# A change to a kernel

A Trainium2 kernel in Tile for eight cores. Each change is traced through the code before it is run; then its result is given, and at the end why.

## The kernel

This version passes the check below.

~~~python
import numpy as np
import ml_dtypes
import concourse.bass as bass
import concourse.tile as tile
from concourse import mybir
from concourse.libnrt import PhysicalAddress, get_dma_mask_from_physical, logical_to_physical_core_id
BF = mybir.dt.bfloat16
F16 = mybir.dt.float16
F32 = mybir.dt.float32
ACTF = mybir.ActivationFunctionType
OP = mybir.AluOpType
AX = mybir.AxisListType
NEG = -1.0e30
MROW = 11
MSC = 64.0
def input_shard_spec():
    return {"L0_attn_x": (("core_a", "core_b", "hbm"), None, None)}
def _bc(ap, axis, n):
    shape = list(ap.shape)
    shape[axis] = n
    return ap.broadcast_to(shape)
def _consts():
    ident = np.eye(128)
    mask = np.where(np.arange(128)[None, :] > np.arange(128)[:, None], NEG, 0.0)
    jt = np.zeros((128, 256))
    for p in range(128):
        if p % 32 in (8, 9, 10):
            jt[p] = np.arange(256)
        if p % 32 == MROW:
            jt[p] = MSC
    start = 2.0 ** (-(2.0 ** (-(4 - 3))))
    slopes = [np.float32(start * start**i) for i in range(16)]
    al = np.zeros((128, 4), np.float32)
    for g in range(4):
        for r in range(4):
            s = np.float32(slopes[4 * g + r])
            for k in range(3):
                part = np.float32(s.astype(ml_dtypes.bfloat16))
                al[32 * r + 8 + k, g] = -part
                s = np.float32(s - part)
    rank = np.tile(8.0 - np.arange(8), (128, 1))
    return (
        np.concatenate([ident, al, rank], axis=1).astype(ml_dtypes.bfloat16),
        np.concatenate([jt, mask, mask.T], axis=1).astype(ml_dtypes.bfloat16),
    )
def kernel(tc, ins, outs):
    nc = tc.nc
    x_d = ins["L0_attn_x"]
    out = outs[0]
    ca_np, cb_np = _consts()
    ca_d = nc.inline_tensor(ca_np, name="ca")
    cb_d = nc.inline_tensor(cb_np, name="cb")
    with (
        tc.sbuf_pool(name="s", bufs=1) as s,
        tc.sbuf_pool(name="w", bufs=2) as w,
        tc.psum_pool(name="pa", bufs=2) as pa,
        tc.psum_pool(name="pf", bufs=2) as pf,
        tc.psum_pool(name="py", bufs=1) as py,
        tc.psum_pool(name="pm", bufs=1) as pm,
    ):
        x = s.tile([128, 2, 2, 128], BF, name="x")
        ca = s.tile([128, 140], BF, name="ca")
        cb = s.tile([128, 512], BF, name="cb")
        la = s.tile([128, 3, 32], BF, name="la")
        lb = s.tile([128, 128], BF, name="lb")
        wqkv = s.tile([128, 3, 128], BF, name="wqkv")
        wp = s.tile([128, 128], BF, name="wp")
        wr = s.tile([128, 8], BF, name="wr")
        br = s.tile([128, 8], BF, name="br")
        b1 = s.tile([8, 512], BF, name="b1")
        b2 = s.tile([8, 128], BF, name="b2")
        w1 = s.tile([128, 8, 512], BF, name="w1")
        w2 = s.tile([128, 8, 4, 128], BF, name="w2")
        nc.vector.memset(la[:], 0.0)
        nc.sync.dma_start(out=x[:], in_=x_d[:, :, :].rearrange("b (p c) d -> p b c d", c=2))
        nc.scalar.dma_start(out=ca[:], in_=ca_d[:, :])
        for i, n in enumerate("qkv"):
            nc.gpsimd.dma_start(out=la[:, i, 0:8], in_=ins["L0_attn_A" + n][:, :])
            (nc.scalar, nc.scalar, nc.gpsimd)[i].dma_start(out=lb[32 * i : 32 * i + 8, :], in_=ins["L0_attn_B" + n][:, :])
            nc.sync.dma_start(out=wqkv[:, i], in_=ins["L0_attn_W" + n][:, :])
        nc.sync.dma_start(out=wr[:], in_=ins["L0_ffn_Wr"][:, :])
        nc.sync.dma_start(out=cb[:], in_=cb_d[:, :])
        nc.gpsimd.dma_start(out=br[:], in_=_bc(ins["L0_ffn_br"][:].unsqueeze(0), 0, 128))
        nc.sync.dma_start(out=b1[:], in_=ins["L0_ffn_b1"][:, :])
        for h in range(2):
            es = slice(4 * h, 4 * h + 4)
            nc.sync.dma_start(out=w1[:, es], in_=ins["L0_ffn_W1"][es].rearrange("e d h -> d e h"))
            nc.sync.dma_start(out=w2[:, es], in_=ins["L0_ffn_W2"][es].rearrange("e (p c) d -> p e c d", c=4))
        nc.sync.dma_start(out=b2[:], in_=ins["L0_ffn_b2"][:, :])
        nc.sync.dma_start(out=wp[:], in_=ins["L0_attn_Wp"][:, :])
        ident = ca[:, 0:128]
        alb = ca[:, 128:132]
        rank = ca[:, 132:140]
        jt = cb[:, 0:256]
        mask2 = _bc(cb[:, 256:384].unsqueeze(1), 1, 2)
        maskT2 = _bc(cb[:, 384:512].unsqueeze(1), 1, 2)
        tiny = s.tile([128, 4], F32, name="tiny")
        mhalf = s.tile([128, 4], F32, name="mhalf")
        wz = s.tile([128, 512], BF, name="wz")
        nc.vector.memset(tiny[:], 1.0)
        nc.vector.memset(wz[:], 0.0)
        tiny3 = s.tile([128, 4], F32, name="tiny3")
        nc.scalar.activation(tiny3[:], tiny[:], ACTF.Exp)
        nc.gpsimd.memset(mhalf[:], -0.5)
        psel = s.tile([128, 16, 32], BF, name="psel")
        nc.gpsimd.memset(psel[:], 0.0)
        ones = s.tile([128, 128], BF, name="ones")
        nc.gpsimd.memset(ones[:], 1.0)
        tiny2 = s.tile([128, 4], F32, name="tiny2")
        nc.gpsimd.tensor_tensor(tiny2[:], tiny[:], mhalf[:], OP.pow)
        nc.gpsimd.tensor_copy(psel[:, :, 0:8], ident.rearrange("p (h d) -> p h d", d=8))
        psel = psel[:].rearrange("p h d -> p (h d)")
        pz = py.tile([128, 512], F32, name="pz", tag="y")
        for _ in range(10):
            nc.tensor.matmul(pz[:], wz[:, 0:128], wz[:], start=True, stop=True)
        st = s.tile([128, 4, 6], F32, name="st")
        mv = s.tile([128, 4, 2], F32, name="mv")
        rstd = s.tile([128, 4], F32, name="rstd")
        xn = s.tile([128, 4, 128], F16, name="xn")
        xc = x[:].rearrange("p b c d -> p (b c) d")
        for c in range(4):
            nc.vector.bn_stats(st[:, c], xc[:, c])
        for c in range(4):
            nc.vector.bn_aggr(mv[:, c], st[:, c])
        ve = s.tile([128, 4], F32, name="ve")
        nc.vector.tensor_scalar(ve[:], mv[:, :, 1], 1e-5, None, OP.add)
        nc.gpsimd.tensor_tensor(rstd[:], ve[:], mhalf[:], OP.pow)
        nmr = s.tile([128, 2], F32, name="nmr")
        nc.vector.scalar_tensor_tensor(nmr[:], mv[:, 2:4, 0], -1.0, rstd[:, 2:4], OP.mult, OP.mult)
        for c in range(2):
            nc.vector.tensor_scalar(xn[:, c], xc[:, c], mv[:, c, 0:1], rstd[:, c : c + 1], OP.subtract, OP.mult)
            nc.scalar.activation(
                xn[:, c + 2], xc[:, c + 2], ACTF.Identity, bias=nmr[:, c : c + 1], scale=rstd[:, c + 2 : c + 3]
            )
        al = s.tile([128, 4], F32, name="al")
        nc.vector.tensor_copy(al[:], alb)
        xT = s.tile([128, 4, 128], BF, name="xT")
        pt = pf.tile([128, 4, 128], BF, name="pt", tag="f")
        for c in range(4):
            nc.tensor.transpose(pt[:, c], xc[:, c], ident)
        nc.scalar.copy(xT[:], pt[:])
        aT = s.tile([96, 128], BF, name="aT")
        ps = pf.tile([96, 128], BF, name="paT", tag="f")
        nc.tensor.transpose(ps[:], la[:].rearrange("p n r -> p (n r)"), ident)
        nc.scalar.activation(aT[:], ps[:], ACTF.Copy, scale=2.0)
        pab = pa.tile([128, 2, 512], F32, name="pab", tag="a")
        pav = pm.tile([128, 128], F32, name="pav", tag="m")
        for i in range(3):
            dst = pab[:, i, 0:128] if i < 2 else pav[:]
            nc.tensor.matmul(dst, aT[32 * i : 32 * i + 8, :], lb[32 * i : 32 * i + 8, :], start=True, stop=True)
        we = s.tile([128, 3, 128], F16, name="we")
        nc.vector.tensor_tensor(we[:, 0:2], pab[:, :, 0:128], wqkv[:, 0:2], OP.add)
        nc.vector.tensor_tensor(we[:, 2], pav[:], wqkv[:, 2], OP.add)
        xnT = s.tile([128, 2, 256], F16, name="xnT")
        ptn = pm.tile([128, 2, 2, 128], F32, name="ptn", tag="m")
        for c in range(4):
            nc.tensor.matmul(ptn[:, c // 2, c % 2], xn[:, c], ident, start=True, stop=True)
        pw = pa.tile([128, 2, 512], F32, name="pw", tag="a")
        nc.tensor.matmul(pw[:, 0], we[:, 0], psel, start=True, stop=True)
        nc.tensor.matmul(pw[:, 1], we[:, 1], psel, start=True, stop=True)
        pwv = pf.tile([128, 128], F32, name="pwv", tag="f")
        nc.tensor.matmul(pwv[:], we[:, 2], ident, start=True, stop=True)
        wqT = s.tile([128, 512], F16, name="wqT")
        wkT = s.tile([128, 512], F16, name="wkT")
        wvT = s.tile([128, 128], F16, name="wvT")
        nc.scalar.activation(wqT[:], pw[:, 0], ACTF.Copy, scale=1.0 / np.sqrt(8.0))
        nc.scalar.copy(wkT[:], pw[:, 1])
        nc.scalar.copy(wvT[:], pwv[:])
        nc.scalar.copy(xnT[:, 0].rearrange("d (p c) -> d p c", c=2), ptn[:, 0].rearrange("d c p -> d p c"))
        nc.vector.tensor_copy(xnT[:, 1].rearrange("d (p c) -> d p c", c=2), ptn[:, 1].rearrange("d c p -> d p c"))
        xnT2 = xnT[:].rearrange("d b t -> d (b t)")
        qT, kT = [], []
        for g in range(4):
            ps = pa.tile([128, 2, 512], F32, name="pqk", tag="a")
            nc.tensor.matmul(ps[:, 0], wqT[:, g * 128 : g * 128 + 128], xnT2, start=True, stop=True)
            nc.tensor.matmul(ps[:, 1], wkT[:, g * 128 : g * 128 + 128], xnT2, start=True, stop=True)
            qg = s.tile([128, 2, 256], F16, name=f"qT{g}")
            nc.scalar.activation(qg[:].rearrange("p b t -> p (b t)"), ps[:, 0], ACTF.Identity, bias=al[:, g : g + 1])
            kg = s.tile([128, 2, 256], F16, name=f"kT{g}")
            nc.vector.tensor_tensor(
                kg[:], ps[:, 1].rearrange("p (b t) -> p b t", b=2), _bc(jt.unsqueeze(1), 1, 2), OP.add
            )
            qT.append(qg)
            kT.append(kg)
        nm = [s.tile([128, 4, 32], BF, name=f"nm{i}") for i in range(2)]
        mT = [s.tile([128, 128], F16, name=f"mT{i}") for i in range(8)]
        for i in range(2):
            nc.gpsimd.memset(nm[i][:], 0.0)
        prl = pm.tile([128, 5, 8], F32, name="prl", tag="m")
        for c in range(4):
            nc.tensor.matmul(prl[:, c], xT[:, c], wr[:], start=True, stop=True)
        nc.tensor.matmul(prl[:, 4], ones[:], wr[:], start=True, stop=True)
        lg = s.tile([128, 5, 8], F32, name="lg")
        nc.scalar.copy(lg[:], prl[:])
        lgc = s.tile([128, 4, 8], F32, name="lgc")
        nc.gpsimd.tensor_tensor(lgc[:], _bc(mv[:, :, 0:1], 2, 8), _bc(lg[:, 4:5], 1, 4), OP.mult)
        nc.gpsimd.tensor_tensor(lgc[:], lg[:, 0:4], lgc[:], OP.subtract)
        nc.gpsimd.tensor_tensor(lgc[:], lgc[:], _bc(rstd[:].unsqueeze(2), 2, 8), OP.mult)
        nc.gpsimd.tensor_tensor(lgc[:], lgc[:], _bc(br[:].unsqueeze(1), 1, 4), OP.add)
        lmx = s.tile([128, 4], F32, name="lmx")
        nc.vector.tensor_reduce(lmx[:], lgc[:], axis=AX.X, op=OP.max)
        eqm = s.tile([128, 4, 8], F32, name="eqm")
        nc.vector.tensor_tensor(eqm[:], lgc[:], _bc(lmx[:].unsqueeze(2), 2, 8), OP.is_equal)
        nc.gpsimd.tensor_tensor(eqm[:], eqm[:], _bc(rank.unsqueeze(1), 1, 4), OP.mult)
        idx = s.tile([128, 4], BF, name="idx")
        nc.vector.tensor_reduce(idx[:], eqm[:], axis=AX.X, op=OP.max)
        pidx = pm.tile([128, 2, 2, 128], F32, name="pidx", tag="m")
        for c in range(4):
            nc.tensor.matmul(
                pidx[:, c // 2, c % 2], _bc(idx[:, c : c + 1], 1, 128), ident, start=True, stop=True
            )
        idxb = s.tile([128, 2, 256], BF, name="idxb")
        for b in range(2):
            nc.scalar.copy(idxb[:, b].rearrange("d (p c) -> d p c", c=2), pidx[:, b].rearrange("d c p -> d p c"))
        b1T = s.tile([128, 4, 8], F32, name="b1T")
        xm = s.tile([128, 8, 512], BF, name="xm")
        idxb2 = idxb[:].rearrange("d b t -> d (b t)")
        def ffn_bias():
            ps = pf.tile([128, 4, 8], F32, name="pb1", tag="f")
            b1v = b1[:].rearrange("e (p c) -> e p c", c=4)
            for c in range(4):
                nc.tensor.matmul(ps[:, c], b1v[:, :, c], ident[0:8, 0:8], start=True, stop=True)
            nc.scalar.copy(b1T[:], ps[:])
        def ffn_mask(e):
            mk = w.tile([128, 512], BF, name="mk")
            nc.vector.tensor_scalar(mk[:], idxb2, float(8 - e), None, OP.is_equal)
            nc.gpsimd.tensor_tensor(xm[:, e], mk[:], xnT2, OP.mult)
        v1 = s.tile([128, 4, 16, 9], F16, name="v1")
        nc.gpsimd.memset(v1[:], 1.0)
        def vproj():
            ps = pm.tile([128, 4, 128], F32, name="pv", tag="m")
            for c in range(4):
                nc.tensor.matmul(ps[:, c], xnT2[:, c * 128 : c * 128 + 128], wvT[:], start=True, stop=True)
            nc.scalar.copy(v1[:, :, :, 0:8], ps[:].rearrange("p c (h d) -> p c h d", d=8))
        wpT = s.tile([128, 128], BF, name="wpT")
        def wp_prep():
            ps = pf.tile([128, 128], BF, name="pwp", tag="f")
            nc.tensor.transpose(ps[:], wp[:], ident)
            nc.scalar.activation(wpT[:], ps[:], ACTF.Copy, scale=0.5)
        yT = py.tile([128, 512], F32, name="yT", tag="y")
        hq = []
        def ffn_up(n):
            e, c = divmod(n, 4)
            w1v = w1[:, e].rearrange("d (p c) -> d p c", c=4)
            ps = pf.tile([128, 512], F32, name="ph", tag="f")
            nc.tensor.matmul(ps[:], w1v[:, :, c], xm[:, e], start=True, stop=True)
            h = w.tile([128, 512], BF, name="h", bufs=4)
            if n % 5 < 3:
                nc.scalar.activation(h[:], ps[:], ACTF.Relu, bias=b1T[:, c, e : e + 1])
            else:
                nc.vector.tensor_scalar(h[:], ps[:], b1T[:, c, e : e + 1], 0.0, OP.add, OP.max)
            hq.append((e, c, h))
        def ffn_down():
            e, c, h = hq.pop(0)
            nc.tensor.matmul(yT[:], w2[:, e, c], h[:], start=(e == 0 and c == 0), stop=False)
            if e == 7 and c == 3:
                ob = _bc(ones[0:8, 0:1], 1, 512)
                nc.tensor.matmul(yT[:], b2[:], ob, start=False, stop=True)
        mx = [s.tile([128, 4, 4, 3], F32, name=f"mx{b}") for b in range(2)]
        def rows(n):
            b, g, rr = n // 8, (n // 2) % 4, n % 2
            return b, g, rr
        def s1(n):
            b, g, rr = rows(n)
            S = pa.tile([128, 2, 512], F32, name="S", tag="a")
            for k in range(2):
                r = 2 * rr + k
                q = qT[g][32 * r : 32 * r + MROW, b]
                kk = kT[g][32 * r : 32 * r + MROW, b]
                nc.tensor.matmul(S[:, k, 0:128], q[:, 0:128], kk[:, 0:128], start=True, stop=False, skip_group_check=True)
                nc.tensor.matmul(S[:, k, 128:384], q[:, 128:256], kk[:, 0:256], start=False, stop=False, skip_group_check=True)
            return S
        def diag(S, m):
            for k in range(2):
                dg = S[:, k].rearrange("p (n c) -> p n c", c=128)[:, 0:4:2]
                nc.tensor.matmul(dg, ident, m, start=False, stop=True, skip_group_check=True)
        def rowmax(n, S):
            b, g, rr = rows(n)
            diag(S, mask2)
            nc.vector.tensor_reduce(
                mx[b][:, g, 2 * rr : 2 * rr + 2, :],
                S[:, :, 0:384].rearrange("p k (n c) -> p k n c", c=128),
                axis=AX.X,
                op=OP.max,
            )
        def fold(b, g):
            i = 4 * b + g
            t = nm[i % 2]
            nc.vector.tensor_copy(t[:, :, 0], mx[b][:, g, :, 0])
            nc.vector.tensor_tensor(t[:, :, 1], mx[b][:, g, :, 1], mx[b][:, g, :, 2], OP.max)
            ps = pf.tile([128, 128], BF, name="pmT", tag="f")
            nc.tensor.transpose(ps[:], t[:].rearrange("p r i -> p (r i)"), ident)
            nc.scalar.activation(mT[i][:], ps[:], ACTF.Copy, scale=-1.0 / MSC)
            for q in range(2):
                nc.sync.dma_start(
                    out=qT[g][MROW : MROW + 97 : 32, b, 128 * q : 128 * q + 128], in_=mT[i][q : q + 97 : 32, :]
                )
        o = s.tile([128, 2, 2, 128], BF, name="o")
        oT = s.tile([128, 2, 256], BF, name="oT")
        pend = {}
        po = {}
        def s2(n):
            b, g, rr = rows(n)
            S = pa.tile([128, 2, 512], F32, name="S", tag="a")
            for k in range(2):
                r = 2 * rr + k
                q = qT[g][32 * r : 32 * r + MROW + 1, b]
                kk = kT[g][32 * r : 32 * r + MROW + 1, b]
                nc.tensor.matmul(S[:, k, 0:256], kk[:, 0:128], q[:, 0:256], start=True, stop=False, skip_group_check=True)
                nc.tensor.matmul(S[:, k, 256:384], kk[:, 128:256], q[:, 128:256], start=False, stop=False, skip_group_check=True)
            return S
        def probs(n, S):
            diag(S, maskT2)
            P = w.tile([128, 2, 384], F16, name="P", bufs=3)
            nc.scalar.activation(P[:], S[:, :, 0:384], ACTF.Exp)
            pend[n] = P
        def pv(n):
            b, g, rr = rows(n)
            P = pend.pop(n)
            if n % 8 == 0:
                po[b] = pm.tile([128, 2, 16, 9], F32, name="po", tag="m")
            p = po[b]
            for k in range(2):
                hh = 4 * g + 2 * rr + k
                nc.tensor.matmul(p[:, 0, hh], P[:, k, 0:128], v1[:, 2 * b, hh], start=True, stop=True, skip_group_check=True)
                nc.tensor.matmul(p[:, 1, hh], P[:, k, 128:256], v1[:, 2 * b, hh], start=True, stop=False, skip_group_check=True)
                nc.tensor.matmul(p[:, 1, hh], P[:, k, 256:384], v1[:, 2 * b + 1, hh], start=False, stop=True, skip_group_check=True)
        def norm(b):
            p = po[b]
            rc = w.tile([128, 2, 16], F32, name="rc")
            nc.vector.reciprocal(rc[:], p[:, :, :, 8])
            nc.vector.tensor_tensor(
                o[:, b].rearrange("p q (h d) -> p q h d", d=8), p[:, :, :, 0:8], _bc(rc[:].unsqueeze(3), 3, 8), OP.mult
            )
            pt = pf.tile([128, 2, 128], BF, name="poT", tag="f")
            for qb in range(2):
                nc.tensor.transpose(pt[:, qb], o[:, b, qb], ident)
            nc.vector.tensor_copy(oT[:, b], pt[:].rearrange("d q t -> d (q t)"))
        th = s.tile([128, 512], F32, name="th")
        gT = s.tile([128, 2, 256], BF, name="gT")
        gt = s.tile([128, 2, 2, 128], BF, name="gt")
        def gate():
            nc.scalar.activation(th[:], yT[:], ACTF.Tanh, scale=0.5)
            nc.vector.scalar_tensor_tensor(gT[:].rearrange("d b t -> d (b t)"), th[:], 1.0, yT[:], OP.add, OP.mult)
            pt = pf.tile([128, 2, 2, 128], BF, name="pgt", tag="f")
            for b in range(2):
                gv = gT[:, b].rearrange("d (p c) -> d p c", c=2)
                for c in range(2):
                    nc.tensor.transpose(pt[:, b, c], gv[:, :, c], ident)
            nc.vector.tensor_copy(gt[:], pt[:])
        res = s.tile([128, 2, 2, 128], BF, name="res")
        def final(b):
            ps = pf.tile([128, 2, 128], F32, name="pao", tag="f")
            ov = oT[:, b].rearrange("d (p c) -> d p c", c=2)
            for c in range(2):
                nc.tensor.matmul(ps[:, c], ov[:, :, c], wpT[:], start=True, stop=True)
            t = w.tile([128, 2, 128], F32, name="t")
            nc.vector.tensor_tensor(t[:], ps[:], gt[:, b], OP.mult)
            nc.vector.tensor_tensor(res[:, b], t[:], x[:, b], OP.add)
        every = [s.tile([128, 7, 256], BF, name=f"every{b}") for b in range(2)]
        def send(cc, b):
            for arm in tc.SwitchCoreId([mybir.EngineType.Pool], n=256):
                base = arm.logical - arm.logical % 8
                rank_ = arm.logical % 8
                phys0 = logical_to_physical_core_id(base, arm.node_id_4) % 128
                if rank_ == 0:
                    inc = 0
                    for r in range(1, 8):
                        ph = logical_to_physical_core_id(base + r, arm.node_id_4) % 128
                        inc += bin(get_dma_mask_from_physical(ph, phys0)).count("1")
                    if b == 0:
                        cc.wait_entry_barrier(synchronizes=[e[:] for e in every])
                    cc.wait_inc(cc.sems[b], inc, acquire=[every[b][:]])
                else:
                    me = int(arm) % 128
                    pa0 = PhysicalAddress.from_phys(phys0)
                    cc.remote_dma(
                        every[b][:, rank_ - 1],
                        res[:, b].rearrange("p c d -> p (c d)"),
                        remote_sem=cc.sems[b],
                        pid=pa0.pnc,
                        routing_id=pa0.rid,
                        dma_engine_mask=get_dma_mask_from_physical(me, phys0),
                    )
        SK = 5
        N = 16
        st_ = {"f": 0}
        ffn_bias()
        for e in range(8):
            ffn_mask(e)
        def up(k):
            for _ in range(k):
                if st_["f"] < 32:
                    ffn_up(st_["f"])
                    st_["f"] += 1
        def down(keep):
            while len(hq) > keep:
                ffn_down()
        for b in range(2):
            nc.gpsimd.memset(every[b][:], 0.0)
        with tc.collective(replica_groups=[list(range(8))], shared_outs=[e[:] for e in every], sems=2) as cc:
            with tc.manual_schedule(engines={mybir.EngineType.PE}):
                for i in range(N + SK + 1):
                    j = i - SK
                    Sa = s1(i) if i < N else None
                    Sb = s2(j) if 0 <= j < N else None
                    if Sa is not None:
                        rowmax(i, Sa)
                    if Sb is not None:
                        probs(j, Sb)
                    if i == 0:
                        vproj()
                    if i >= 1:
                        up(1)
                        down(2)
                        up(1)
                    if j - 1 >= 0:
                        pv(j - 1)
                        if j - 1 == 7:
                            norm(0)
                    down(2)
                    if 1 <= i < SK:
                        up(1)
                        down(2)
                    if st_["f"] == 32:
                        down(0)
                    if i < N and i % 2 == 1:
                        fold(i // 8, (i // 2) % 4)
                    if i == 2:
                        wp_prep()
                    if i == 15:
                        gate()
                        final(0)
                norm(1)
                final(1)
            for b in range(2):
                send(cc, b)
        orow = out[:, :, :].rearrange("b (p c) d -> p b (c d)", c=2)
        nc.sync.dma_start(out=orow[:, 0:1], in_=res[:, 0:1].rearrange("p b c d -> p b (c d)"))
        nc.sync.dma_start(out=orow[:, 2:16:2], in_=every[0][:])
        nc.scalar.dma_start(out=orow[:, 1:2], in_=res[:, 1:2].rearrange("p b c d -> p b (c d)"))
        nc.scalar.dma_start(out=orow[:, 3:9:2], in_=every[1][:, 0:3])
        nc.sync.dma_start(out=orow[:, 9:16:2], in_=every[1][:, 3:7])
~~~

## The check

Each version is built for the chip and then run in the instruction-level simulator with its race detector on. The run must end, and the outputs must be finite and agree with the reference within bounds. A version can fail by a data race, a semaphore race, a deadlock, NaN or inf, wrong values, a read of memory that it has not written, or a refusal by the build. The simulator fills memory that was never written with NaN and refuses most reads of bytes that still belong to an earlier tile. Tile gives a tile its slot at its first write; tiles of one tag take their slots in the order in which the code first writes them, while other ready work may be reordered; a deadlock over slots is found when the kernel is built.

## Change 1, to the kernel above

~~~diff
--- before.py
+++ after.py
@@ -75,9 +75,10 @@
         nc.sync.dma_start(out=x[:], in_=x_d[:, :, :].rearrange("b (p c) d -> p b c d", c=2))
         nc.scalar.dma_start(out=ca[:], in_=ca_d[:, :])
         for i, n in enumerate("qkv"):
-            nc.gpsimd.dma_start(out=la[:, i, 0:8], in_=ins["L0_attn_A" + n][:, :])
-            (nc.scalar, nc.scalar, nc.gpsimd)[i].dma_start(out=lb[32 * i : 32 * i + 8, :], in_=ins["L0_attn_B" + n][:, :])
-            nc.sync.dma_start(out=wqkv[:, i], in_=ins["L0_attn_W" + n][:, :])
+            (nc.sync, nc.sync, nc.scalar)[i].dma_start(out=la[:, i, 0:8], in_=ins["L0_attn_A" + n][:, :])
+            nc.gpsimd.dma_start(out=lb[32 * i : 32 * i + 8, :], in_=ins["L0_attn_B" + n][:, :])
+        for i, n in enumerate("qkv"):
+            (nc.scalar, nc.sync, nc.sync)[i].dma_start(out=wqkv[:, i], in_=ins["L0_attn_W" + n][:, :])
         nc.sync.dma_start(out=wr[:], in_=ins["L0_ffn_Wr"][:, :])
         nc.sync.dma_start(out=cb[:], in_=cb_d[:, :])
         nc.gpsimd.dma_start(out=br[:], in_=_bc(ins["L0_ffn_br"][:].unsqueeze(0), 0, 128))
@@ -97,21 +98,23 @@
         tiny = s.tile([128, 4], F32, name="tiny")
         mhalf = s.tile([128, 4], F32, name="mhalf")
         wz = s.tile([128, 512], BF, name="wz")
+        every = [s.tile([128, 7, 256], BF, name=f"every{b}") for b in range(2)]
         nc.vector.memset(tiny[:], 1.0)
         nc.vector.memset(wz[:], 0.0)
         tiny3 = s.tile([128, 4], F32, name="tiny3")
         nc.scalar.activation(tiny3[:], tiny[:], ACTF.Exp)
         nc.gpsimd.memset(mhalf[:], -0.5)
         psel = s.tile([128, 16, 32], BF, name="psel")
-        nc.gpsimd.memset(psel[:], 0.0)
+        nc.vector.memset(psel[:], 0.0)
+        nc.vector.memset(every[0][:], 0.0)
+        nc.vector.memset(every[1][:, 3:7], 0.0)
+        nc.gpsimd.memset(every[1][:, 0:3], 0.0)
         ones = s.tile([128, 128], BF, name="ones")
         nc.gpsimd.memset(ones[:], 1.0)
-        tiny2 = s.tile([128, 4], F32, name="tiny2")
-        nc.gpsimd.tensor_tensor(tiny2[:], tiny[:], mhalf[:], OP.pow)
         nc.gpsimd.tensor_copy(psel[:, :, 0:8], ident.rearrange("p (h d) -> p h d", d=8))
         psel = psel[:].rearrange("p h d -> p (h d)")
         pz = py.tile([128, 512], F32, name="pz", tag="y")
-        for _ in range(10):
+        for _ in range(6):
             nc.tensor.matmul(pz[:], wz[:, 0:128], wz[:], start=True, stop=True)
         st = s.tile([128, 4, 6], F32, name="st")
         mv = s.tile([128, 4, 2], F32, name="mv")
@@ -125,24 +128,22 @@
         ve = s.tile([128, 4], F32, name="ve")
         nc.vector.tensor_scalar(ve[:], mv[:, :, 1], 1e-5, None, OP.add)
         nc.gpsimd.tensor_tensor(rstd[:], ve[:], mhalf[:], OP.pow)
-        nmr = s.tile([128, 2], F32, name="nmr")
-        nc.vector.scalar_tensor_tensor(nmr[:], mv[:, 2:4, 0], -1.0, rstd[:, 2:4], OP.mult, OP.mult)
-        for c in range(2):
+        nmr = s.tile([128, 1], F32, name="nmr")
+        nc.vector.scalar_tensor_tensor(nmr[:], mv[:, 3:4, 0], -1.0, rstd[:, 3:4], OP.mult, OP.mult)
+        nc.scalar.activation(xn[:, 3], xc[:, 3], ACTF.Identity, bias=nmr[:], scale=rstd[:, 3:4])
+        for c in range(3):
             nc.vector.tensor_scalar(xn[:, c], xc[:, c], mv[:, c, 0:1], rstd[:, c : c + 1], OP.subtract, OP.mult)
-            nc.scalar.activation(
-                xn[:, c + 2], xc[:, c + 2], ACTF.Identity, bias=nmr[:, c : c + 1], scale=rstd[:, c + 2 : c + 3]
-            )
         al = s.tile([128, 4], F32, name="al")
         nc.vector.tensor_copy(al[:], alb)
-        xT = s.tile([128, 4, 128], BF, name="xT")
-        pt = pf.tile([128, 4, 128], BF, name="pt", tag="f")
-        for c in range(4):
-            nc.tensor.transpose(pt[:, c], xc[:, c], ident)
-        nc.scalar.copy(xT[:], pt[:])
         aT = s.tile([96, 128], BF, name="aT")
         ps = pf.tile([96, 128], BF, name="paT", tag="f")
         nc.tensor.transpose(ps[:], la[:].rearrange("p n r -> p (n r)"), ident)
         nc.scalar.activation(aT[:], ps[:], ACTF.Copy, scale=2.0)
+        xT = s.tile([128, 4, 128], BF, name="xT")
+        pt = pf.tile([128, 4, 128], BF, name="pt", tag="f")
+        for c in range(4):
+            nc.tensor.transpose(pt[:, c], xc[:, c], ident)
+        nc.scalar.copy(xT[:], pt[:])
         pab = pa.tile([128, 2, 512], F32, name="pab", tag="a")
         pav = pm.tile([128, 128], F32, name="pav", tag="m")
         for i in range(3):
@@ -288,6 +289,9 @@
             t = nm[i % 2]
             nc.vector.tensor_copy(t[:, :, 0], mx[b][:, g, :, 0])
             nc.vector.tensor_tensor(t[:, :, 1], mx[b][:, g, :, 1], mx[b][:, g, :, 2], OP.max)
+        def fold_b(b, g):
+            i = 4 * b + g
+            t = nm[i % 2]
             ps = pf.tile([128, 128], BF, name="pmT", tag="f")
             nc.tensor.transpose(ps[:], t[:].rearrange("p r i -> p (r i)"), ident)
             nc.scalar.activation(mT[i][:], ps[:], ACTF.Copy, scale=-1.0 / MSC)
@@ -332,6 +336,7 @@
             nc.vector.tensor_tensor(
                 o[:, b].rearrange("p q (h d) -> p q h d", d=8), p[:, :, :, 0:8], _bc(rc[:].unsqueeze(3), 3, 8), OP.mult
             )
+        def norm_b(b):
             pt = pf.tile([128, 2, 128], BF, name="poT", tag="f")
             for qb in range(2):
                 nc.tensor.transpose(pt[:, qb], o[:, b, qb], ident)
@@ -342,6 +347,7 @@
         def gate():
             nc.scalar.activation(th[:], yT[:], ACTF.Tanh, scale=0.5)
             nc.vector.scalar_tensor_tensor(gT[:].rearrange("d b t -> d (b t)"), th[:], 1.0, yT[:], OP.add, OP.mult)
+        def gate_b():
             pt = pf.tile([128, 2, 2, 128], BF, name="pgt", tag="f")
             for b in range(2):
                 gv = gT[:, b].rearrange("d (p c) -> d p c", c=2)
@@ -357,7 +363,6 @@
             t = w.tile([128, 2, 128], F32, name="t")
             nc.vector.tensor_tensor(t[:], ps[:], gt[:, b], OP.mult)
             nc.vector.tensor_tensor(res[:, b], t[:], x[:, b], OP.add)
-        every = [s.tile([128, 7, 256], BF, name=f"every{b}") for b in range(2)]
         def send(cc, b):
             for arm in tc.SwitchCoreId([mybir.EngineType.Pool], n=256):
                 base = arm.logical - arm.logical % 8
@@ -386,8 +391,6 @@
         N = 16
         st_ = {"f": 0}
         ffn_bias()
-        for e in range(8):
-            ffn_mask(e)
         def up(k):
             for _ in range(k):
                 if st_["f"] < 32:
@@ -396,42 +399,49 @@
         def down(keep):
             while len(hq) > keep:
                 ffn_down()
-        for b in range(2):
-            nc.gpsimd.memset(every[b][:], 0.0)
         with tc.collective(replica_groups=[list(range(8))], shared_outs=[e[:] for e in every], sems=2) as cc:
-            with tc.manual_schedule(engines={mybir.EngineType.PE}):
+            with tc.manual_schedule(engines={mybir.EngineType.PE, mybir.EngineType.Pool}):
+                for e in range(8):
+                    ffn_mask(e)
                 for i in range(N + SK + 1):
                     j = i - SK
                     Sa = s1(i) if i < N else None
                     Sb = s2(j) if 0 <= j < N else None
                     if Sa is not None:
                         rowmax(i, Sa)
+                        if i % 2 == 1:
+                            fold(i // 8, (i // 2) % 4)
                     if Sb is not None:
                         probs(j, Sb)
                     if i == 0:
                         vproj()
-                    if i >= 1:
+                    if i >= 2:
                         up(1)
                         down(2)
                         up(1)
+                    if i <= N and i >= 2 and i % 2 == 0:
+                        fold_b((i - 2) // 8, ((i - 2) // 2) % 4)
                     if j - 1 >= 0:
                         pv(j - 1)
                         if j - 1 == 7:
                             norm(0)
+                        if j - 1 == 8:
+                            norm_b(0)
                     down(2)
-                    if 1 <= i < SK:
+                    if 2 <= i < SK + 2:
                         up(1)
                         down(2)
                     if st_["f"] == 32:
                         down(0)
-                    if i < N and i % 2 == 1:
-                        fold(i // 8, (i // 2) % 4)
                     if i == 2:
                         wp_prep()
-                    if i == 15:
+                    if i == 16:
                         gate()
+                    if i == 17:
+                        gate_b()
                         final(0)
                 norm(1)
+                norm_b(1)
                 final(1)
             for b in range(2):
                 send(cc, b)
~~~

### Trace

1. The diff, hunk by hunk.
   - Loads: `la` moves to sync/sync/scalar, `lb` all to gpsimd, `wqkv` to scalar/sync/sync in a second loop.
   - Setup: `every` is allocated early. `psel`, `every[0]` and `every[1][:, 3:7]` are zeroed on vector, and `every[1][:, 0:3]` on gpsimd. `tiny2` and its pow are removed, and the warm-up matmuls drop from 10 to 6.
   - Norm: `nmr` becomes [128,1]. Chunk 3 goes on ScalarE, chunks 0 to 2 on VectorE.
   - `paT` and `pt` (both tag "f" of `pf`) swap order.
   - `fold`, `norm` and `gate` are each split, giving `fold_b`, `norm_b`, `gate_b`.
   - `ffn_mask` moves inside the collective and the manual schedule, which now also covers Pool.
   - Main loop: FFN work starts at i=2 with extra `up` for 2 <= i < 7; `fold` comes right after `rowmax`, `fold_b` at even i from 2 to 16; `norm_b(0)` at j-1=8; `gate` at i=16; `gate_b` and `final(0)` at i=17.

2. Loads. `la` is zeroed by `nc.vector.memset(la[:], 0.0)` before the DMAs overwrite columns 0:8 of each 32. Tile tracks the write-after-write across engines. Each byte of `lb` read, `lb[32 * i : 32 * i + 8, :]`, is written by a DMA, and no DMA casts. `wqkv` gets all three slices. Closed.

3. Zeroing. `every[1]` has 7 slots: 3:7 by vector and 0:3 by gpsimd, so all are covered. `psel` is zeroed on vector, then gpsimd copies `psel[:, :, 0:8]` from `ident`, a dependency Tile sees. `tiny2` had no other reader. `tiny` still feeds `tiny3`, and `mhalf` is still read by the `rstd` pow.

4. Does the moved zeroing still precede remote writes? The `every` memsets are traced before `tc.collective(... shared_outs=...)`, as before, and rank 0 runs `cc.wait_entry_barrier(synchronizes=[e[:] for e in every])` in `send(cc, 0)`. That call names both buffers, so the barrier's signal depends on the zeroing. Most of the zeroing moving to VectorE does not alter that: dependencies go by tile access. The remaining question is whether the `send` arms on Pool, outside the manual schedule, come after the manual Pool instructions. They follow in code, and `send(cc, b)` reads `res[:, b]`, which depends on `final(b)`.

5. Norm. `nmr` = -mean*rstd from `mv[:, 3:4, 0]` and `rstd[:, 3:4]`, both [128,1]. The activation on chunk 3 uses `bias=nmr[:]`, `scale=rstd[:, 3:4]`. Vector does c=0,1,2 with its own mean and rstd. All four `xn` chunks are written.

6. `paT`/`pt` order. `pf` has two slots of tag "f". Now paT is first, pt second, pwv third. paT is read by the `aT` copy, pt by the `xT` copy, and neither waits for a later "f" tile. Before the manual block the PE order is free apart from dependencies. Closed.

7. PSUM capacity. `pa` holds 2 tiles of [128,2,512] F32, 4 KiB each, so 4 banks; `pf` 2 banks; `py` 1; `pm` 1. The total is 8, unchanged.

8. Manual Pool order. Pool instructions within the block are only the eight `nc.gpsimd.tensor_tensor(xm[:, e], mk[:], xnT2, OP.mult)`, in order e=0..7. Each needs `mk` from vector, and `mk` has 2 slots in `w` (bufs=2). Vector writes mk e=2 after Pool has read mk e=0. Pool needs nothing from the block beyond `mk` and `xnT2`, so no cycle. `mk` needs `idxb2`, which is produced outside the block: `pidx` matmuls, then ScalarE copies. Those PE matmuls and the Pool router ops (`lgc`, `eqm`) are traced earlier. Could Pool's earlier unpinned instructions, such as `nc.gpsimd.memset(v1[:], 1.0)`, land after the pinned ones and close a cycle? The `v1` memset is traced before the block and depends on nothing. `lgc` and `eqm` are ancestors of `idx`, so they necessarily precede the masks. No cycle appears.

9. PE order with slots of tag "a". Each iteration writes s1(i), then s2(j) from i=5, with 2 slots. s1(i) needs the slot of s1(i-1)'s or s2's predecessor, freed by `rowmax` or `probs` of the earlier iteration. Within an iteration PE issues s1(i), s2(j), diag(Sa), diag(Sb). At i=6, s1(6) takes the slot of s1(5), released by the rowmax reduce of 5, and s2(1) takes the slot of s2(0), released by Exp. The PE matmuls that both releases depend on were issued before. No cycle.

10. Fold timing. `fold` at odd i writes `nm[k % 2]` on vector, with k = 4 * b + g the fold index, and `fold_b` at even i+1 transposes it. For fold index 0 (b=0,g=0): `rowmax(1)`, fold at i=1, fold_b at i=2 with `((2 - 2) // 8, 0)` = (0,0). At i=4: (0, 1). At i=8: (0, 6//2 % 4 = 3). At i=10: (1, 0). At i=16: (14//8=1, 7%4=3). All eight occur: i=2,4,...,16. `nm` reuse: fold index k+2 runs at i=2k+5, after fold_b k at i=2k+2. Writer-after-reader is tracked in the right trace order.

11. Is the stabiliser row written before s2 reads it? s2(j) runs at i=j+5 and reads `qT[g][32 * r : 32 * r + MROW + 1, b]`. For j=0, i=5, group (0,0) is written by fold_b at i=2. For j=2, i=7, fold_b(0,1) was at i=4. For j=14, i=19, fold_b(1,3) was at i=16. In general group k first reads at i=2k+5 and is written at i=2k+2, so the write is traced earlier. PE order: the transpose is issued before. The DMA from `mT` is issued on sync and the dependency is tracked. The row's write-after-read against s1 reads is harmless: s1 reads rows up to MROW exclusive. `nc.sync` queue items ahead are the loads, which depend on nothing in the block, and the earlier `fold_b` row DMAs, whose transposes PE issued before.

12. FFN counts. i=2..6: three ups each gives 15. Then two per iteration from i=7: 15+2m; 31 at i=14, and at i=15 the 32nd, with the second `up` doing nothing. `down(0)` runs at i=15, since `st_["f"] == 32`, draining `hq` and issuing the b2 matmul with `stop=True`. `gate()` at i=16 reads a complete `yT`. `h` has 4 slots: `up` puts 1, down(2) keeps 2, `up` makes 3; then down(2), `up` makes 3, down(2). At most 3 are held. Fine.

13. `py` tag "y" has one slot: `pz` then `yT`. `pz` is never read; its release depends only on the PE writes. yT's first write has `start=True` at e=0,c=0. Good.

14. Tag "f" in PE order. ffn_bias is before the block and takes a slot that the `b1T` copy then frees. Within the block: at i=2 ph, ph, pmT, ph, pwp; the waits go to ScalarE or VectorE consumers. ScalarE and VectorE are not pinned, yet could their order clash? Their instructions depend only on PE results issued earlier. ph evacuation needs an `h` slot, freed by `ffn_down` already issued on PE at least two ups earlier: h index n waits for down of n-4, issued before ph n. Closed.

15. Tag "m". Sequence: ... prl, pidx, pv at i=0, po[0] first written at j=0 (i=6), po[1] at j=8, i.e. pv(8) when j-1=8, i=14. po[0] is released by `norm(0)`'s vector ops, issued at i=13 after pv(7). So pv(8) on PE waits for vector reciprocal and multiply on po[0], which depend on pv(7). Then `norm_b(0)` at i=14 transposes `o[:, 0]`. The `if` order is pv(8), then norm_b(0). No cycle. norm_b(1) follows norm(1).

16. `vproj` at i=0: the `pv` tile waits for `pidx`, read by ScalarE copies. In PE order s1(0), diag, then vproj; `pidx` matmuls precede the block. Masks are traced first but have no PE instruction. Closed.

17. gate and final. `gate()` at i=16, `gate_b()` at 17 transposes `gT` into `gt`, then `final(0)` uses `oT[:, 0]` (norm_b(0) at i=14), `wpT` (i=2) and `gt`. `final(1)` follows norm_b(1). The loop reaches i=21, so both 16 and 17 occur. `rc` and `t` in `w` have two buffers.

18. xm before ffn_up: up(1) at i=2 reads `xm[:, 0]`, traced after the masks. PE waits on Pool; Pool needs vector's `mk`, which needs nothing of the block's PE. No cycle.

19. SBUF growth: `every` is unchanged in size, `tiny2` removed, `nmr` smaller. No space issue.

20. Operand legality. `nc.vector.memset(psel[:], 0.0)` is SBUF bf16; gpsimd touches SBUF only. The split tiles are read under the same names. Pool under manual scheduling also issues SWDGE loads outside the block; whether the builder objects to a block on Pool inside a collective is not printed, but `send` stays outside it.

21. Weighing. No fault was found. The riskiest new access is the delayed `fold_b` row write against s2's read, closed by group k being written at i=2k+2 and read from i=2k+5. The residual risk is the collective with a pinned Pool queue. The forecast is a pass.

Verdict before the run: it passes the check (chance of passing: 83 in 100).

### Result

The version passed the check.

## Why change 1 passed

A near version failed with a data race:

~~~text
concourse.bass_interp.WorkerRaceCondition: Worker process crashed during simulation: 1 (exit code 1)
Worker 1 raised bass_rust.RaceCondition: Multi-core race on every0_310: prior op issued by core 0, current op issued by core 4 (detected on core 0)
WRITE(every0_310) without proper synchronization with prior op WRITE(every0_310) which is core 0 Pool instruction #30, but this WRITE is only synchronized with core 0 Pool instructions through #4.
Prior Instruction I-347 :  PL Memset wait:S[DMAHOSTGEN0_88]>=16 out=[dt.bfloat16@every0_310_set:[[1792, 128], [1, 1792]]] mode=Const constant=0  update:S[Pool_88]++1 layer=timed_kernel
[cut]
~~~

From that version to this one:

~~~diff
--- before.py
+++ after.py
@@ -99,4 +99,5 @@
         mhalf = s.tile([128, 4], F32, name="mhalf")
         wz = s.tile([128, 512], BF, name="wz")
+        every = [s.tile([128, 7, 256], BF, name=f"every{b}") for b in range(2)]
         nc.vector.memset(tiny[:], 1.0)
         nc.vector.memset(wz[:], 0.0)
@@ -106,4 +107,7 @@
         psel = s.tile([128, 16, 32], BF, name="psel")
         nc.vector.memset(psel[:], 0.0)
+        nc.vector.memset(every[0][:], 0.0)
+        nc.vector.memset(every[1][:, 3:7], 0.0)
+        nc.gpsimd.memset(every[1][:, 0:3], 0.0)
         ones = s.tile([128, 128], BF, name="ones")
         nc.gpsimd.memset(ones[:], 1.0)
@@ -360,5 +364,4 @@
             nc.vector.tensor_tensor(t[:], ps[:], gt[:, b], OP.mult)
             nc.vector.tensor_tensor(res[:, b], t[:], x[:, b], OP.add)
-        every = [s.tile([128, 7, 256], BF, name=f"every{b}") for b in range(2)]
         def send(cc, b):
             for arm in tc.SwitchCoreId([mybir.EngineType.Pool], n=256):
@@ -401,6 +404,4 @@
                 for e in range(8):
                     ffn_mask(e)
-                for b in range(2):
-                    nc.gpsimd.memset(every[b][:], 0.0)
                 for i in range(N + SK + 1):
                     j = i - SK
~~~

The easiest place to break was the zeroing of `every`. The other cores write into core 0's copy through `cc.remote_dma(every[b][:, rank_ - 1], ...)`, so their writes must be ordered after core 0's own memsets. Here the three memsets (`every[0][:]`, `every[1][:, 3:7]`, `every[1][:, 0:3]`) are traced in the setup, before `with tc.collective(..., shared_outs=[e[:] for e in every], sems=2)`. They touch the shared buffers before the collective is opened.

The near version put `nc.gpsimd.memset(every[b][:], 0.0)` inside the collective, in the manually scheduled block after the eight `ffn_mask` calls. Its message names the pair: core 0's Memset of all of `every0`, Pool instruction #30, against core 4's write, which was synchronized only with core 0 Pool instructions through #4. The release that core 4 relied on therefore did not cover the memset.

The two runs support this rule, which no printed line or skill page states: what the entry synchronization covers is what was traced before the collective opened, so a later local write to `shared_outs` that nothing else orders can race with peers' writes. The runs do not separate opening the collective from entering the manually scheduled block, since the near version's memsets sit inside both. The call `cc.wait_entry_barrier(synchronizes=[e[:] for e in every])` is not among the differing lines, so it did not protect the near version. That the early ready signal is what core 4 waited on is likely, not printed.

On a chip. No chip run of this version is shown, and a pass in the simulator leaves that open.

The trace in hindsight. The forecast was right. Step 4 decided it with "The `every` memsets are traced before `tc.collective`". Its further reason is false: "That call names both buffers, so the barrier's signal depends on the zeroing". The near version differs only in the lines shown, so it has the same call, and core 4's write was still ordered only through Pool #4.

Step 15: "first written at j=0 (i=6)" should be j=1, since `j = i - SK`; "po[1] at j=8" should be j=9. The i values 6 and 14 are right, and the conclusion stands.

Step 2's "no DMA casts" rested on input dtypes that are not printed, and step 20 left open whether the builder accepts Pool under manual scheduling inside a collective. The pass settles the second for this build, and the first for the loads on `nc.sync` and `nc.scalar`, because the Trainium skill ("DMA: Bandwidth & Descriptors") allows a casting DMA from GpSimd only. For the `lb` and `br` loads on `nc.gpsimd` it settles only that they are accepted, since a cast would be legal there.

To carry over. When a local memset of a collective's `shared_outs` buffer is moved, check that it is still traced before `with tc.collective(...)`; in this case, naming the buffer in a later `wait_entry_barrier` did not order peers' writes after it.
